# A change to a kernel

A Trainium2 kernel in Tile for eight cores. Each change is traced through the code before it is run; then its result is given, and at the end why.

## The inputs

From the reference program:

~~~python
kernel_name = 'mk_seq_postln_d1_jaxref_r4_c586da'
~~~

The reference program's inputs, by name, type and shape, before any split over the cores:

~~~text
L0_attn_x: bfloat16 [8, 512, 256]
L0_attn_w_qkv: bfloat16 [256, 768]
L0_attn_b_qkv: bfloat16 [768]
L0_attn_w_out: bfloat16 [256, 256]
L0_attn_b_out: bfloat16 [256]
L0_ffn_wqkv: bfloat16 [2, 256, 1536]
L0_ffn_q_scale: bfloat16 [2, 64]
L0_ffn_k_scale: bfloat16 [2, 64]
L0_ffn_wo: bfloat16 [2, 512, 256]
L0_ffn_ln_g: bfloat16 [2, 256]
L0_ffn_ln_b: bfloat16 [2, 256]
L0_ffn_w1: bfloat16 [2, 256, 1364]
L0_ffn_b1: bfloat16 [2, 1364]
L0_ffn_w2: bfloat16 [2, 682, 256]
L0_ffn_b2: bfloat16 [2, 256]
~~~

## The kernel

This version passes the check below. Parts that the changes do not touch are left out, as marked.

~~~python
import random
import ml_dtypes
import numpy as np
from concourse import mybir
F32 = mybir.dt.float32
BF16 = mybir.dt.bfloat16
I32 = mybir.dt.int32
ACT = mybir.ActivationFunctionType
ALU = mybir.AluOpType
AX = mybir.AxisListType
HID = 682
NT = 6
LAST = HID - 5 * 128
def input_shard_spec():
    return {"L0_attn_x": (("core_a", "core_b", "hbm"), None, None)}
def _rope_tables():
    half = np.arange(0, 64, 2, dtype=np.float64)
    inv = 1.0 / 10000.0 ** (half / 64)
    t = np.arange(512, dtype=np.float64)
    fr = t[:, None] * inv[None, :]
    fr = np.concatenate([fr, fr], -1)
    base = (half + 0.4 * 64) / (1.4 * 64)
    power = (t - 256) / 64.0
    sc = base[None, :] ** power[:, None]
    sc = np.concatenate([sc, sc], -1)
    cos, sin = np.cos(fr), np.sin(fr)
    sgn = np.where(np.arange(64) < 32, 1.0, -1.0)[None, :]
    tab = np.stack(
        [
            np.stack([8.0 * cos * sc, cos / sc], 1),
            np.stack([8.0 * sin * sc * sgn, sin / sc * sgn], 1),
        ],
        1,
# ... lines 34 to 38 left out
    def __init__(self, kind):
        self.kind, self.users, self.slot = kind, 0, None
    @property
    def t(self):
        return self.kind.tiles[self.slot]
class Kind:
    def __init__(self, tiles):
        self.tiles = tiles
        self.free = [0.0] * len(tiles)
    def __call__(self):
        return Res(self)
class Op:
    pass
LAT = {"p": 0.22, "s": 0.2, "v": 0.15, "g": 0.15, "x": 0.0, "d": 2.0}
SAFE = 75.0
ENGB = {'p': 0, 's': 0, 'v': 0, 'g': 0, 'x': 0, 'd': 0}
SEED = 393298
FOLD = True
FILL = (0.27, 0.4)
NOISE = 1
WIN = 0.1
TINY = 1e-33
SAME = {"p": 0.0, "s": 0.15, "v": 0.13, "g": 0.1, "x": 0.0, "d": 2.0}
SWITCH = 1.3
SKEW = 0.0
BIAS = {'A0': 11.6, 'A1': 9.1, 'A2': 11, 'A3': 10, 'Q00': 10.1, 'Q01': 0.8, 'Q02': -3.2, 'Q03': 8.9, 'Q10': 8.4, 'Q11': 2, 'Q12': 1, 'Q13': -4.3, 'S00': 11.9, 'S01': 7.7, 'S02': -1.9, 'S03': 7.9, 'S10': 4.4, 'S11': 9.7, 'S12': -2.7, 'S13': 4.6, 'F00': 3, 'F01': -3.3, 'F02': 1, 'F03': 8.8, 'F10': 2.1, 'F11': -8.8, 'F12': -7.7, 'F13': -6.0, 'E': 3.6, 'P': -5.7, 'p': -12.4}
GROUPS = (((0, 1), (2,), (3,)), ((0, 1), (2,), (3,)))
class Graph:
    filler = None
    bias = 0.0
    tag = "P"
    def __init__(self):
        self.ops = []
    def op(self, alts, fn, deps=(), uses=(), tab=None, at=0.0):
        o = Op()
        o.alts, o.fn, o.tab, o.at = alts, fn, tab, at
        o.graph, o.deps = self, [d for d in deps if d is not None and d.graph is self]
        o.uses, o.succ = list(uses), []
        for r in o.uses:
            r.users += 1
        for d in o.deps:
            d.succ.append(o)
        o.nd = len(o.deps)
        o.bias = self.bias
        o.tag = self.tag
        o.end = None
        self.ops.append(o)
        return o
    def run(self):
# ... lines 88 to 101 left out
        while ready:
# ... lines 103 to 135 left out
            (fin, st, sw, e, c), o = best
            slots, taken = [], {}
            for r in o.uses:
                if r.slot is None:
                    k = taken.get(r.kind, 0)
                    slots.append((r, sorted_free[r.kind][k][1]))
                    taken[r.kind] = k + 1
            if e == "p" and self.filler:
                while st - free["p"] >= FILL[1]:
                    avail = sorted((f, i) for i, f in enumerate(self.fill_kind.free) if f is not None and f <= free["p"])
                    if not avail:
                        break
                    z = Op()
                    z.eng, z.start, z.uses, z.deps, z.tag = "p", free["p"], [], [], "z"
                    z.alts, z.bank = {"p": FILL[0]}, avail[-1][1]
                    z.fn = lambda e, z=z: self.filler(z.bank)
# ... lines 152 to 154 left out
                    order.append(z)
            for r, i in slots:
                r.slot = i
                r.kind.free[i] = None
            if sw:
                table = o.tab
            o.eng, o.start, o.end = e, st, st + sw + c
            free[e] = o.end
# ... lines 163 to 168 left out
            for s in o.succ:
                s.nd -= 1
                if s.nd == 0:
                    s.ready_at = {
                        e: max(d.end + (SAME[e] if d.eng == e else LAT[d.eng]) for d in s.deps) for e in s.alts
                    }
                    ready.append(s)
        assert all(o.end is not None for o in self.ops)
        self.makespan = max(o.end for o in order)
        return order
# ... lines 179 to 192 left out
def kernel(tc, ins, outs):
    nc = tc.nc
    out = outs[0]
    from contextlib import ExitStack
    with ExitStack() as ctx:
        const = ctx.enter_context(tc.sbuf_pool(name="const", bufs=1))
        psp = ctx.enter_context(tc.psum_pool(name="psp", bufs=1))
        V, S, G, T = nc.vector, nc.scalar, nc.gpsimd, nc.tensor
        def sb(name, shape, dt=BF16):
            return const.tile(list(shape), dt, name=name)
        g = Graph()
        slow = False
        PS = Kind([psp.tile([128, 512], F32, name=f"bank{i}") for i in range(8)])
        zt_ = const.tile([128, 512], BF16, name="zeros")
        V.memset(zt_[:], 0.0)
        def filler(i):
            T.matmul(PS.tiles[i][:], zt_[:, 0:128], zt_[:], start=True, stop=True)
        g.filler, g.fill_kind = filler, PS
        def slots(name, n, shape, dt=BF16):
            return Kind([sb(f"{name}{i}", shape, dt) for i in range(n)])
        P_A = slots("PA", 6, (128, 4, 512))
        P_B = slots("PB", 8, (128, 2, 2, 128))
        SQ = slots("sq", 4, (128, 8, 64))
        FD = slots("fd", 3, (128, 8, 32), F32)
        QKN = slots("qkn", 6, (128, 8, 64))
        T1 = slots("t1_", 4, (128, 8, 64))
        T2 = slots("t2_", 4, (128, 8, 64))
        SM = slots("sm", 16, (128, 48), F32)
        ZB = slots("zb", 3, (128, 256))
        ZT = slots("zt", 3, (128, 2, 128))
        OB = slots("ob", 4, (128, 8, 64))
        OT = slots("ot", 4, (128, 4, 128))
        HN = slots("hn", 3, (128, 256))
        HT = slots("hnt", 3, (128, 2, 256))
        GL = slots("gl", 4, (128, 256))
        def bank(r, shape, dt=F32):
            n = int(np.prod(shape[1:]))
            ap = r.t[:].bitcast(BF16) if dt == BF16 else r.t[:]
            ap = ap[0 : shape[0], 0:n]
            if len(shape) == 3:
                return ap.rearrange("p (a b) -> p a b", a=shape[1])
            if len(shape) == 4:
                return ap.rearrange("p (a b c) -> p a b c", a=shape[1], b=shape[2])
            return ap
        def evac(e, o, i):
            if e == "v":
                V.tensor_copy(o, i)
            elif e == "s":
                S.activation(o, i, ACT.Copy)
            else:
                G.tensor_copy(o, i)
        def ev_cost(n, engs="vs"):
            c = {"v": 0.08 + n / 960.0, "s": 0.06 + n / 1200.0, "g": 0.2 + n / 1200.0}
            return {e: c[e] for e in engs}
        xw = sb("xw", (128, 4, 256))
        xv = ins["L0_attn_x"][0, :, :].rearrange("(w p) d -> p w d", p=128)
        ident_d = nc.inline_tensor(np.eye(128, dtype=ml_dtypes.bfloat16), name="identc")
        ident = sb("ident", (128, 128))
        wq = sb("wq", (128, 2, 768))
# ... lines 252 to 262 left out
        nc.sync.dma_start(out=xw[:, 1:4, :], in_=xv[:, 1:4, :])
        wqk = sb("wqk", (128, 2, 2, 4, 4, 32))
        V.memset(wqk[:, 0, :, :, :, 16:32], 0.0)
        G.memset(wqk[:, 1, :, :, :, 16:32], 0.0)
        nc.scalar.dma_start(out=wq[:, :, 512:768], in_=wq_v[:, :, 512:768])
        warm = sb("warm", (128, 1), F32)
        V.memset(warm[:], 0.0)
        S.activation(warm[:], warm[:], ACT.Exp)
        bv = sb("bv", (1, 256))
        nc.sync.dma_start(out=bv[:], in_=ins["L0_attn_b_qkv"][512:768].unsqueeze(0))
        wout = sb("wout", (128, 2, 256))
        nc.sync.dma_start(out=wout[:], in_=ins["L0_attn_w_out"][:, :].rearrange("(k p) n -> p k n", p=128))
        bout = sb("bout", (1, 256))
        nc.sync.dma_start(out=bout[:], in_=ins["L0_attn_b_out"][:].unsqueeze(0))
        sh = np.zeros((128, 2, 128), dtype=np.float32)
        for i in range(127):
            sh[i, 0, i + 1] = 1.0
        sh[127, 1, 0] = 1.0
        ki = np.arange(128)[:, None]
        qi = np.arange(128)[None, :]
        mk = np.stack([np.where(ki >= qi, 0.0, -1e30), np.where(ki <= qi, 0.0, -1e30)], 1)
        cc_np = np.concatenate([sh, mk, mk], 1)
        cst_d = nc.inline_tensor(cc_np.astype(ml_dtypes.bfloat16), name="cstc")
        cst = sb("cst", (128, 6, 128))
        shm = cst[:, 0:2, :]
        msk = cst[:, 2:6, :].rearrange("p (a b) n -> p a b n", a=2)
        sel = np.zeros((8, 4, 128))
        for i in range(8):
            sel[i, i % 4, :] = 1.0
        sel_d = nc.inline_tensor(sel.reshape(8, 512).astype(ml_dtypes.bfloat16), name="selc")
        rope_d = nc.inline_tensor(_rope_tables(), name="ropec")
        rope_t = sb("rope", (128, 1024), F32)
        rope = rope_t[:].rearrange("p (w c q d) -> p w c q d", w=4, c=2, q=2)
        every3 = rope_t[:].bitcast(BF16).rearrange("p (r d) -> p r d", r=8)
        LW = []
        for l in range(2):
            w = K()
            w.qks = sb(f"qks{l}", (128, 2, 64))
            nc.sync.dma_start(out=w.qks[:, 0, :], in_=ins["L0_ffn_q_scale"][l, :].partition_broadcast(128))
            nc.sync.dma_start(out=w.qks[:, 1, :], in_=ins["L0_ffn_k_scale"][l, :].partition_broadcast(128))
            w.qkv = sb(f"wqkv{l}", (128, 2, 1536))
            if l == 0:
                nc.sync.dma_start(out=rope, in_=rope_d[:, :, :, :, :])
            nc.sync.dma_start(out=w.qkv[:], in_=ins["L0_ffn_wqkv"][l, :, :].rearrange("(k p) n -> p k n", p=128))
            if l == 0:
                nc.sync.dma_start(out=cst[:], in_=cst_d[:, :, :])
            w.wo = sb(f"wo{l}", (128, 4, 256))
            nc.sync.dma_start(out=w.wo[:], in_=ins["L0_ffn_wo"][l, :, :].rearrange("(k p) n -> p k n", p=128))
            w.lngb = sb(f"lngb{l}", (2, 256))
            nc.sync.dma_start(out=w.lngb[0:1, :], in_=ins["L0_ffn_ln_g"][l, :].unsqueeze(0))
            nc.sync.dma_start(out=w.lngb[1:2, :], in_=ins["L0_ffn_ln_b"][l, :].unsqueeze(0))
            w.b1r = sb(f"b1r{l}", (2, 768))
            G.memset(w.b1r[:, HID:], 0.0)
# ... lines 316 to 322 left out
            nc.sync.dma_start(out=w.w2[0:LAST, 5, :], in_=ins["L0_ffn_w2"][l, 640:HID, :])
            nc.sync.dma_start(out=w.w2[LAST : LAST + 1, 5, :], in_=ins["L0_ffn_b2"][l, :].unsqueeze(0))
            w.tab = sb(f"tab{l}", (128, 4, 2, 2, 64))
            w.hT = sb(f"hT{l}", (128, 1440))
            w.u = sb("u", (128, NT, 512)) if l == 0 else LW[0].u
            w.rT = sb(f"rT{l}", (128, 2, 2))
            w.lgf = sb(f"lgf{l}", (128, 2), F32)
            w.bias = sb(f"bias{l}", (128, 2, NT), F32)
            w.b1c = sb(f"b1c{l}", (128, NT, 2), F32)
            w.w1s = sb(f"w1s{l}", (128, 2, 2 * HID))
# ... lines 333 to 347 left out
        VA = [sb(f"va{w}", (128, 16, 17)) for w in range(4)]
        for w in range(4):
            G.memset(VA[w][:, :, 16:17], 1.0)
        BVA = [[sb(f"bva{l}{w}", (128, 8, 65)) for w in range(4)] for l in range(2)]
# ... lines 352 to 356 left out
        BKT = [[sb(f"bkt{l}{w}", (128, 4, 128)) for w in range(4)] for l in range(2)]
        QT = slots("qt", 4, (128, 4, 128))
        qts = {}
        xs = [[sb(f"x{i + 1}_{w}", (128, 256)) for w in range(4)] for i in range(4)]
        def load(t):
            return g.op({"x": 0.0}, None, at=t)
# ... lines 363 to 366 left out
        L_cst = load(12.5)
# ... lines 368 to 372 left out
        for kt in range(2):
            def f(e, kt=kt):
                (V if e == "v" else G).tensor_copy(
                    wqk[:, kt, :, :, :, 0:16].rearrange("p q t j d -> p (q t j) d"),
                    wq[:, kt, 0:512].rearrange("p (h d) -> p h d", d=16),
                )
            o_wqk.append(g.op({"v": 0.3, "g": 0.6}, f, [L_wqk]))
        def transposes(dst, src, n, deps, engs, src_use=(), dst_use=()):
            r = PS()
            def f(e):
                pt = bank(r, (128, n, 128), BF16)
                s = src()
                for i in range(n):
                    T.transpose(pt[:, i, :], s[:, i * 128 : (i + 1) * 128], ident[:])
# ... lines 387 to 404 left out
        QK = sb("QK", (128, 2, 4, 512))
        def minus_max(nk, mask, qk, deps):
            sm, hn = SM(), HN()
            ops = []
            for j in range(4):
                r = PS()
                def f(e, j=j, r=r):
                    s_ = bank(r, (128, nk, 128))
                    for k in range(nk):
                        m = mask(k)
                        if m is not None:
                            T.matmul(s_[:, k, :], m, ident[:], start=True, stop=False)
                        lhsT, rhs = qk(j, k)
                        T.matmul(s_[:, k, :], lhsT, rhs, start=m is None, stop=True)
                a = g.op({"p": 1.0}, f, deps, [r])
                ops.append(
                    g.op(
                        {"v": 0.6},
                        lambda e, j=j, r=r: V.tensor_reduce(
                            sm.t[:, j : j + 1], bank(r, (128, nk * 128)), AX.X, ALU.max
                        ),
                        [a],
                        [r, sm],
                    )
                )
            hl = lambda: sm.t[:, 16:20].bitcast(BF16)
            def f(e):
                V.tensor_scalar(hl()[:, 0:4], sm.t[:, 0:4], -1.0, None, ALU.mult)
                V.tensor_tensor(sm.t[:, 8:12], sm.t[:, 0:4], hl()[:, 0:4], ALU.add)
                V.tensor_scalar(hl()[:, 4:8], sm.t[:, 8:12], -1.0, None, ALU.mult)
            a = g.op({"v": 0.3}, f, ops, [sm])
            r = PS()
            a = g.op(
                {"p": 0.1}, lambda e: T.transpose(bank(r, (8, 128), BF16), hl(), ident[:]), [a], [sm, r]
            )
            def f(e):
                V.memset(hn.t[:, 0:128], 0.0)
                V.tensor_copy(hn.t[0:8, 0:128], bank(r, (8, 128), BF16))
            g.op({"v": 0.2}, f, [a], [r, hn])
            return hn
# ... lines 445 to 455 left out
                def f(e, q=q, r=r):
                    pp = bank(r, (128, 4, 128))
                    for t in range(4):
                        T.matmul(
                            pp[:, t, :],
                            brow8[:, 16 * q + 4 * t : 16 * q + 4 * t + 4, :].rearrange("o j d -> o (j d)"),
                            ones[:],
                            start=True,
                            stop=False,
                        )
                        for kt in range(2):
                            T.matmul(
                                pp[:, t, :],
                                wqk[:, kt, q, t, :, :].rearrange("p j d -> p (j d)"),
                                xT[:, kt, cols],
                                start=False,
                                stop=kt == 1,
                            )
# ... lines 474 to 482 left out
                def f(e, q=q):
                    src, dst = QK[:, q, :, cols], qk2[w % 2][q]
                    if e == "s":
                        S.activation(dst, src, ACT.Square)
                    else:
                        (V if e == "v" else G).tensor_tensor(dst, src, src, ALU.mult)
# ... lines 489 to 496 left out
            def f(e, r=r):
                pn = bank(r, (128, 8, 4))
                for q in range(2):
                    for t in range(4):
                        T.matmul(pn[:, q * 4 + t, :], qk2[w % 2][q][:, t, :], gmask[:], start=True, stop=True)
# ... lines 502 to 557 left out
        g.bias = 0.0
# ... lines 559 to 562 left out
            def f(e, w=w, r=r):
                for kt in range(2):
                    T.matmul(
                        bank(r, (128, 256)),
                        xT[:, kt, w * 128 : (w + 1) * 128],
                        wq[:, kt, 512:768],
                        start=kt == 0,
                        stop=kt == 1,
                    )
# ... lines 572 to 584 left out
        def f(e, r=r):
            pb = bank(r, (128, 4), BF16)
            for kt in range(2):
                T.transpose(pb[:, 2 * kt : 2 * kt + 1], bv[:, kt * 128 : (kt + 1) * 128], ident[0:1, 0:1])
# ... lines 589 to 598 left out
        def f(e, r=r):
            for kt in range(2):
                T.matmul(bank(r, (1, 256)), bvT[:, kt : kt + 1], wout[:, kt, :], start=kt == 0, stop=kt == 1)
# ... lines 602 to 604 left out
        )
        def layernorm(dst, src, src_use, deps, psum, dst_use=()):
            sm = SM()
            c = [sm]
# ... lines 609 to 630 left out
            def fl(e):
                if e == "v":
                    V.tensor_scalar(dst(), src(), sm.t[:, 8:9], sm.t[:, 16:17], ALU.subtract, ALU.mult)
                else:
                    S.activation(dst(), src(), ACT.Identity, bias=sm.t[:, 20:21], scale=sm.t[:, 16:17])
# ... lines 636 to 642 left out
        def stage_a(w):
# ... lines 644 to 647 left out
            for t0 in range(0, 4, npk):
# ... lines 649 to 660 left out
                pr = P_SLOW() if slow else P_A()
                def fs(e, t0=t0, br=br, nm=nm):
                    if slow:
                        for j in range(4):
                            s_ = bank(br[j], (128, nk, 128))
                            T.matmul(
                                s_,
                                zt_[:, 128 * j : 128 * j + 128],
                                nm.t[:, 0:128].unsqueeze(1).to_broadcast([128, nk, 128]),
                                start=True,
                                stop=False,
                                skip_group_check=True,
                            )
                            T.matmul(
                                s_[:, w, :], ident[:], msk[:, 0, 1, :], start=False, stop=False, skip_group_check=True
                            )
                    for t in range(t0, t0 + npk):
                        for kb in range(nk):
                            for j in range(4):
                                rr = 32 * j
                                T.matmul(
                                    bank(br[j], (128, npk, nk * 128))[:, t - t0, kb * 128 : (kb + 1) * 128],
                                    QK[rr : rr + 32, 1, t, kb * 128 : (kb + 1) * 128],
                                    QK[rr : rr + 32, 0, t, w * 128 : (w + 1) * 128],
                                    start=not slow,
                                    stop=True,
                                    skip_group_check=slow,
                                )
# ... lines 689 to 694 left out
                for j in range(4):
                    def fe(e, j=j, br=br, pr=pr):
                        S.activation(
                            pr.t[:, j, 0 : npk * nk * 128].rearrange("p (t n) -> p t n", t=npk),
                            bank(br[j], (128, npk, nk * 128)),
                            ACT.Exp,
                            scale=0.25,
                        )
                    ex.append(g.op({"s": 0.06 + npk * nk * 128 / 1200}, fe, [sc], [br[j], pr], tab="e"))
                def fa(e, pr=pr):
                    v = pr.t[:, :, 0 : npk * nk * 128].rearrange("p j (t n) -> p j t n", t=npk)
                    for j in range(4) if npk > 1 else (None,):
                        vv = v[:, :, 0, w * 128 :] if j is None else v[:, j, :, w * 128 :]
                        G.affine_select(
# ... lines 709 to 712 left out
                            fill=0.0,
                            base=0,
                            channel_multiplier=-1,
                        )
                af = None if slow else g.op({"g": 0.62 if npk == 1 else 4 * (0.2 + npk * 128 / 1200)}, fa, ex, [pr])
                def fp(e, t0=t0, pr=pr):
                    zp = bank(zr, (128, 16, 17))
                    for t in range(t0, t0 + npk):
                        for j in range(4):
                            for kb in range(nk):
                                c = (t - t0) * nk * 128 + kb * 128
                                T.matmul(
                                    zp[:, 4 * t + j, :],
                                    pr.t[:, j, c : c + 128],
                                    VA[kb][:, 4 * t + j, :],
                                    start=kb == 0,
                                    stop=kb == w,
                                )
                pvs.append(g.op({"p": 0.031 * npk * 4 * nk}, fp, (ex if slow else [af]) + o_VA[0:nk], [pr, zr]))
            sm, zb, zt = SM(), ZB(), ZT()
            n = g.op(
                {"v": 0.15},
                lambda e: V.reciprocal(sm.t[:, 0:16].unsqueeze(2), bank(zr, (128, 16, 17))[:, :, 16:17]),
                pvs,
                [zr, sm],
            )
            n = g.op(
                {"v": 0.34},
                lambda e: V.tensor_tensor(
                    zb.t[:].rearrange("p (h d) -> p h d", d=16),
                    bank(zr, (128, 16, 17))[:, :, 0:16],
                    sm.t[:, 0:16].unsqueeze(2).to_broadcast([128, 16, 16]),
                    ALU.mult,
                ),
# ... lines 747 to 751 left out
            def fo(e):
                po = bank(pr, (128, 256))
                T.matmul(po, e0[:], brow[:], start=True, stop=False)
                T.matmul(po, ident[:], xw[:, w, :], start=False, stop=False)
                for kt in range(2):
                    T.matmul(po, zt.t[:, kt, :], wout[:, kt, :], start=False, stop=kt == 1)
            po = g.op({"p": 0.55}, fo, [tz, o_brow], [pr, zt])
            o_x[0][w] = layernorm(lambda: xs[0][w][:], lambda: bank(pr, (128, 256)), pr, [po], True)
        def prep(l):
            w = LW[l]
            qa = sb(f"qa{l}", (128, 2, 64), F32)
            w.shift = sb(f"shift{l}", (128, 4), F32)
            def two(e):
                return V if e == "v" else G
            c = {"v": 0.1, "g": 0.3}
            o = g.op({"v": 0.14}, lambda e: V.scalar_tensor_tensor(qa[:], w.qks[:], -1.0, w.qks[:], ALU.mult, ALU.max), [L_qks[l]])
            o = g.op(
                {"v": 0.14}, lambda e: V.tensor_tensor(qa[:, :, 0:32], qa[:, :, 0:32], qa[:, :, 32:64], ALU.max), [o]
            )
            o = g.op(
                c, lambda e: two(e).tensor_tensor(qa[:, 0, 0:32], qa[:, 0, 0:32], qa[:, 1, 0:32], ALU.mult), [o]
            )
            o = g.op(
                {"v": 0.1}, lambda e: V.tensor_reduce(w.shift[:, 0:1], qa[:, 0, 0:32], AX.X, ALU.max), [o]
            )
            o = g.op(
                c,
                lambda e: two(e).tensor_scalar(w.shift[:, 1:2], w.shift[:, 0:1], 8.4, -SAFE, ALU.mult, ALU.add),
                [o],
            )
            o = g.op(
                c,
                lambda e: two(e).tensor_scalar(w.shift[:, 2:3], w.shift[:, 1:2], 0.0, -1.0, ALU.max, ALU.mult),
                [o],
            )
            w.msk = sb(f"msk{l}", (128, 2, 2, 128))
            w.o_msk = g.op(
                {"v": 0.3, "g": 0.65},
                lambda e: two(e).tensor_scalar(w.msk[:], msk, w.shift[:, 2:3], None, ALU.add),
                [o, L_cst],
            )
            w.o_tab = []
            for wi in range(4):
                def f(e, wi=wi):
                    for cs in range(2):
                        (V if e == "v" else G).tensor_tensor(
                            w.tab[:, wi, cs, :, :], rope[:, wi, cs, :, :], w.qks[:], ALU.mult
                        )
                w.o_tab.append(g.op({"v": 0.45, "g": 0.8}, f, [L_rope, L_qks[l]]))
            r = PS()
            def f(e, r=r):
                pb = bank(r, (128, 8, 2), BF16)
                for k in range(2):
                    T.transpose(pb[:, k, :], w.lngb[:, k * 128 : (k + 1) * 128], ident[0:2, 0:2])
                for i in range(NT):
                    T.transpose(pb[:, 2 + i, :], w.b1r[:, i * 128 : (i + 1) * 128], ident[0:2, 0:2])
            a = g.op({"p": 0.5}, f, [L_sm[l], L_id], [r])
            def f(e, r=r):
                pb = bank(r, (128, 8, 2), BF16)
                V.tensor_copy(w.rT[:], pb[:, 0:2, :])
                V.tensor_copy(w.lgf[:], pb[:, 0:2, 0])
                V.tensor_copy(w.b1c[:], pb[:, 2:8, :])
            a = g.op({"v": 0.25}, f, [a], [r])
            r2 = PS()
            def f(e):
                pc = bank(r2, (128, 2, NT))
                for ag in range(2):
                    for i in range(NT):
                        c0 = ag * HID + i * 128
                        m = 128 if i < 5 else LAST
                        for kt in range(2):
                            T.matmul(
                                pc[0:m, ag, i : i + 1],
                                w.w1[:, kt, c0 : c0 + m],
                                w.rT[:, kt, 1:2],
                                start=kt == 0,
                                stop=kt == 1,
                            )
            z = g.op({"v": 0.08}, lambda e: V.memset(bank(r2, (128, 2, NT)), 0.0), [a, L_w1[l]], [r2])
            b = g.op({"p": 0.9}, f, [a, L_w1[l], z], [r2])
            w.o_bias = g.op(
                {"v": 0.1},
                lambda e: V.tensor_tensor(
                    w.bias[:], bank(r2, (128, 2, NT)), w.b1c[:].rearrange("p n a -> p a n"), ALU.add
                ),
                [b],
# ... lines 838 to 840 left out
            for kt in range(2):
# ... lines 842 to 849 left out
                )
        o_kT, o_qT, o_bva, o_hT = {}, {}, {}, {}
        def attn_qkv(l, w):
            W = LW[l]
# ... lines 854 to 863 left out
            def proj(r, c, more=()):
                def f(e):
                    for kt in range(2):
                        T.matmul(
                            bank(r, (128, 512)), hl[kt], W.qkv[:, kt, c * 512 : (c + 1) * 512], start=kt == 0, stop=kt == 1
                        )
                return g.op({"p": 0.5}, f, hdeps + [L_wqkv[l]], [r] + list(more))
            tab = W.tab[:, w, :, :, :]
            sm = SM()
            qrs, qns, sqs, bs = [], [], [], []
            for c in range(2):
# ... lines 875 to 884 left out
                )
            def fs(e, c):
                V.tensor_reduce(sm.t[:, 8 * c : 8 * c + 8], sqs[c].t[:], AX.X, ALU.add)
            red = []
# ... lines 889 to 911 left out
            def ss_y_tt():
                return sm.t[:, 0:16], sm.t[:, 16:32], sm.t[:, 32:48]
            def n1(e):
                ss, y, tt = ss_y_tt()
                V.tensor_scalar(ss, ss, 1e-24, None, ALU.max)
            def n2(e):
                ss, y, tt = ss_y_tt()
                V.tensor_scalar(y.bitcast(I32), ss.bitcast(I32), -0.5, float(0x5F3759DF), ALU.mult, ALU.add)
            def n3(e):
                ss, y, tt = ss_y_tt()
                V.scalar_tensor_tensor(tt, y, -0.5, y, ALU.mult, ALU.mult)
            def n4(e):
                ss, y, tt = ss_y_tt()
                V.tensor_tensor(tt, tt, ss, ALU.mult)
            def n5(e):
                ss, y, tt = ss_y_tt()
                V.scalar_tensor_tensor(y, tt, 1.5, y, ALU.add, ALU.mult)
            nw = red
            for f in (n1, n2, n3, n4, n5, n3, n4, n5):
                nw = [g.op({"v": 0.085}, f, nw, [sm])]
            nw = nw[0]
            for c in range(2):
                qr, qn, t1, t2, rr = qrs[c], qns[c], T1(), T2(), PS()
                def fq(e, c=c, qr=qr, qn=qn):
                    V.tensor_tensor(
                        qn.t[:],
                        bank(qr, (128, 8, 64)),
                        sm.t[:, 16 + 8 * c : 24 + 8 * c].unsqueeze(2).to_broadcast([128, 8, 64]),
                        ALU.mult,
                    )
                q = g.op({"v": 0.6}, fq, [nw], [qr, sm, qn])
                def f1(e, c=c, qn=qn, t1=t1):
                    (V if e == "v" else G).tensor_tensor(
                        t1.t[:], qn.t[:], tab[:, 0, c, :].unsqueeze(1).to_broadcast([128, 8, 64]), ALU.mult
                    )
                def f2(e, c=c, qn=qn, t2=t2):
                    for hf in range(2):
                        x, y = hf * 32, (1 - hf) * 32
                        (V if e == "v" else G).tensor_tensor(
                            t2.t[:, :, y : y + 32],
                            qn.t[:, :, x : x + 32],
                            tab[:, 1, c, x : x + 32].unsqueeze(1).to_broadcast([128, 8, 32]),
                            ALU.mult,
                        )
                u1 = g.op({"v": 0.36, "g": 1.1}, f1, [q, W.o_tab[w]], [qn, t1])
                u2 = g.op({"v": 0.45, "g": 1.2}, f2, [q, W.o_tab[w]], [qn, t2])
                def fr(e, t1=t1, t2=t2, rr=rr):
                    rp = bank(rr, (128, 4, 128))
                    t1f = t1.t[:].rearrange("p h d -> p (h d)")
                    t2f = t2.t[:].rearrange("p h d -> p (h d)")
                    for i in range(4):
                        T.matmul(rp[:, i, :], t1f[:, i * 128 : (i + 1) * 128], ident[:], start=True, stop=False)
                        T.matmul(rp[:, i, :], t2f[:, i * 128 : (i + 1) * 128], ident[:], start=False, stop=True)
                m = g.op({"p": 0.5}, fr, [u1, u2], [t1, t2, rr])
                if c == 0:
                    qt = qts[l, w] = QT()
                    ev = g.op(
                        ev_cost(512), lambda e, qt=qt, rr=rr: evac(e, qt.t[:], bank(rr, (128, 4, 128))), [m], [rr, qt]
                    )
                else:
                    dst = BKT[l][w]
                    ev = g.op(
                        ev_cost(512), lambda e, dst=dst, rr=rr: evac(e, dst[:], bank(rr, (128, 4, 128))), [m], [rr]
                    )
                (o_qT if c == 0 else o_kT)[l, w] = ev
            vr = PS()
            a = proj(vr, 2)
            o_bva[l, w] = g.op(
                ev_cost(512),
                lambda e: evac(e, BVA[l][w][:, :, 0:64], bank(vr, (128, 8, 64))),
                [a],
                [vr],
            )
        sums = sb("sums", (128, 2, 4, 8), F32)
        o_sums = []
        def attn_sm(l, w):
            W = LW[l]
            xi = 2 * l
            nb = 1 if w == 0 else 2
            ob, ot, sm, orrs, ns = OB(), OT(), SM(), [], []
            nrm = []
            for gg in range(2):
                nm = None
                if slow:
                    def qk(j, k, gg=gg):
                        i, rr = 2 * gg + j // 2, 64 * (j % 2)
                        return qts[l, w].t[rr : rr + 64, i, :], BKT[l][w + 1 - nb + k][rr : rr + 64, i, :]
                    nm = minus_max(nb, lambda k: msk[:, 0, 2 - nb + k, :], qk, [])
                br = [PS(), PS()]
                pb = [P_B(), P_B()]
                def fs(e, gg=gg, br=br, nm=nm):
                    sc = [bank(b_, (128, 2, 2, 128)) for b_ in br]
                    for e_ in range(2):
                        T.matmul(
                            sc[e_][:, :, 2 - nb :, :],
                            ident[:],
                            (msk if slow else W.msk)[:, :, 2 - nb :, :],
                            start=True,
                            stop=False,
                            skip_group_check=True,
                        )
                        for a in range(2 if slow else 0):
                            for b in range(2 - nb, 2):
                                j = 2 * a + e_
                                T.matmul(
                                    sc[e_][:, a, b, :],
                                    zt_[:, 128 * j : 128 * j + 128],
                                    nm.t[:, 0:128],
                                    start=False,
                                    stop=False,
                                    skip_group_check=True,
                                )
                    for a in range(2):
                        for b in range(2 - nb, 2):
                            for e_ in range(2):
                                rr = 64 * e_
                                T.matmul(
                                    sc[e_][:, a, b, :],
                                    BKT[l][w - 1 + b][rr : rr + 64, 2 * gg + a, :],
                                    qts[l, w].t[rr : rr + 64, 2 * gg + a, :],
                                    start=False,
                                    stop=True,
                                    skip_group_check=True,
                                )
                deps = [o_qT[l, w]] + [o_kT[l, w - 1 + b] for b in range(2 - nb, 2)] + [W.o_msk]
                s = g.op({"p": 0.4 * nb + 0.2}, fs, deps, br + pb + [qts[l, w]] + ([nm] if slow else []))
                ex = []
                for e_ in range(2):
                    def fe(e, e_=e_, br=br, pb=pb):
                        sc = bank(br[e_], (128, 2, 2, 128))
                        if nb == 2:
                            S.activation(pb[e_].t[:], sc, ACT.Exp)
                        else:
                            S.activation(pb[e_].t[:, :, 1, :], sc[:, :, 1, :], ACT.Exp)
                    ex.append(g.op({"s": 0.06 + nb * 256 / 1200}, fe, [s], [br[e_], pb[e_]], tab="e"))
                orr = PS()
                def fp(e, gg=gg, orr=orr, pb=pb):
                    op = bank(orr, (128, 4, 65))
                    for a in range(2):
                        for e_ in range(2):
                            h = 2 * (2 * gg + a) + e_
                            for b in range(2 - nb, 2):
                                T.matmul(
                                    op[:, 2 * a + e_, :],
                                    pb[e_].t[:, a, b, :],
                                    BVA[l][w - 1 + b][:, h, :],
                                    start=b == 2 - nb,
                                    stop=b == 1,
                                )
                p = g.op(
                    {"p": 0.13 * nb + 0.05}, fp, ex + [o_bva[l, w - 1 + b] for b in range(2 - nb, 2)], [orr, ob] + pb
                )
                ssum = sums[:, l, w, 4 * gg : 4 * gg + 4].unsqueeze(2)
                n = g.op(
                    {"v": 0.1},
                    lambda e, orr=orr, ssum=ssum: V.tensor_scalar(
                        ssum, bank(orr, (128, 4, 65))[:, :, 64:65], 1e-36, None, ALU.max
                    ),
                    [p],
                    [orr],
                )
                o_sums.append(n)
                orrs.append(orr)
                ns.append(n)
            rcp = g.op(
                {"v": 0.08},
                lambda e: V.reciprocal(sm.t[:, 0:8], sums[:, l, w, :]),
                ns,
                [sm],
            )
            for gg in range(2):
                nrm.append(
                    g.op(
                        {"v": 0.34},
                        lambda e, gg=gg: V.tensor_tensor(
                            ob.t[:, 4 * gg : 4 * gg + 4, :],
                            bank(orrs[gg], (128, 4, 65))[:, :, 0:64],
                            sm.t[:, 4 * gg : 4 * gg + 4].unsqueeze(2).to_broadcast([128, 4, 64]),
                            ALU.mult,
                        ),
                        [rcp],
                        [orrs[gg], sm, ob],
                    )
                )
            tz = transposes(
                lambda: ot.t[:], lambda: ob.t[:].rearrange("p h d -> p (h d)"), 4, nrm, "vs", [ob], [ot]
            )
            pr = PS()
            def fo(e):
                T.matmul(bank(pr, (128, 256)), ident[:], xs[xi][w][:], start=True, stop=False)
                for i in range(4):
                    T.matmul(bank(pr, (128, 256)), ot.t[:, i, :], W.wo[:, i, :], start=False, stop=i == 3)
            po = g.op({"p": 0.68}, fo, [tz, L_wo[l], o_x[xi][w]], [pr, ot])
            o_x[xi + 1][w] = g.op(
                ev_cost(256), lambda e: evac(e, xs[xi + 1][w][:], bank(pr, (128, 256))), [po], [pr]
            )
        def ffn(l, ws):
            W = LW[l]
            xi = 2 * l + 1
            n = len(ws)
            N = 128 * n
            hnt = HT()
            hd = []
            for k, w in enumerate(ws):
                pr, hn = PS(), HN()
                def fh(e, w=w, pr=pr):
                    ph = bank(pr, (128, 256))
                    x2 = xs[xi]
                    T.matmul(ph[:, 0:128], ident[:], x2[w][:, 0:128], start=True, stop=True)
                    T.matmul(ph[:, 128:256], shm[:, 0, :], x2[w][:, 128:256], start=True, stop=w == 0)
                    if w > 0:
                        T.matmul(ph[:, 128:256], shm[:, 1, :], x2[w - 1][:, 128:256], start=False, stop=True)
                h = g.op({"p": 0.2}, fh, [o_x[xi][w], L_cst] + ([o_x[xi][w - 1]] if w else []), [pr])
                ln = layernorm(lambda hn=hn: hn.t[:], lambda pr=pr: bank(pr, (128, 256)), pr, [h], True, [hn])
                hd.append(
# ... lines 1127 to 1135 left out
                def fu(e, i=i, m=m, pr=pr):
                    pu = bank(pr, (128, 2, N))
                    for ag in (1, 0):
                        c0 = ag * HID + i * 128
                        for kt in range(2):
                            T.matmul(
                                pu[0:m, ag, :],
                                W.w1s[:, kt, c0 : c0 + m],
                                hnt.t[:, kt, 0:N],
                                start=kt == 0,
                                stop=kt == 1,
                            )
# ... lines 1148 to 1174 left out
                def fw(e, w=w, pr=pr):
                    po = bank(pr, (128, 256))
                    T.matmul(po, ident[:], xs[xi][w][:], start=True, stop=False)
                    if l == 1:
                        T.matmul(po, ident[:], xs[0][w][:], start=False, stop=False)
                    for i in range(NT):
                        m = 128 if i < 5 else LAST + 1
                        T.matmul(
                            po, W.u[0:m, i, w * 128 : (w + 1) * 128], W.w2[0:m, i, :], start=False, stop=i == NT - 1
                        )
# ... lines 1185 to 1196 left out
        def layers():
            for l in range(2):
                for w in range(4):
                    g.bias = SKEW * (3 - w)
                    g.tag = f"Q{l}{w}"
                    attn_qkv(l, w)
                    g.tag = f"S{l}{w}"
                    attn_sm(l, w)
                for ws in GROUPS[l]:
                    g.bias = SKEW * (3 - ws[-1])
                    g.tag = f"F{l}{ws[0]}"
                    ffn(l, ws)
# ... lines 1209 to 1212 left out
        g.bias = 0.0
# ... lines 1214 to 1221 left out
        P_SLOW = Kind(P_A.tiles[3:6])
# ... lines 1223 to 1243 left out
        def gather(dst, src, sem):
            inc = cc[0].remote_dma_broadcast_einops(dst, src, remote_sem=sem, repeat="R p f -> S p R f")
            cc[0].wait_inc(sem, inc, acquire=[dst])
        def send(w):
            gather(every[w], mine[w][:], cc[0].sems[w])
        def store(w):
            nc.sync.dma_start(
                out=out[:, w * 128 : (w + 1) * 128, :].rearrange("r p f -> p r f"), in_=every[w]
            )
        def send_op(f, deps):
            o = g.op({"g": 0.4}, f, deps)
            o.is_send = True
            return o
# ... lines 1257 to 1281 left out
        def emit(ops):
            with tc.manual_schedule():
                for o in ops:
                    if o.fn is not None:
                        o.fn(o.eng)
# ... lines 1287 to 1289 left out
        g, slow = Graph(), True
# ... lines 1291 to 1306 left out
~~~

## The check

Each version is built for the chip and then run in the instruction-level simulator with its race detector on. The run must end, and the outputs must be finite and agree with the reference within bounds. A version can fail by a data race, a semaphore race, a deadlock, NaN or inf, wrong values, a read of memory that it has not written, or a refusal by the build. The simulator fills memory that was never written with NaN and refuses most reads of bytes that still belong to an earlier tile. Tile gives a tile its slot at its first write; tiles of one tag take their slots in the order in which the code first writes them, while other ready work may be reordered; a deadlock over slots is found when the kernel is built. The race detector takes semaphore waits and drains, with what follows from them, as order. Queue order serves between TensorE's matmuls and transposes, except in the row-tile case below; on another engine it does not order a compute instruction's write after an earlier compute instruction's read, whatever the distance. It also counts as data races, when nothing orders them, two engines on one PSUM bank and 32-partition quadrant, reads included; two matmuls from different row tiles of one tiling mode into one bank and quadrant; and two Pool instructions in which different Q7 cores both read or both write the same 16 partitions, the cores being counted from each operand's start partition. A wait on an engine's compute instruction covers its earlier compute instructions. Most reads of SBUF or PSUM bytes last written under another tensor's name are refused, padding included.

## Change 1, to the kernel above

~~~diff
--- before.py
+++ after.py
@@ -211,7 +211,7 @@
         def slots(name, n, shape, dt=BF16):
             return Kind([sb(f"{name}{i}", shape, dt) for i in range(n)])
         P_A = slots("PA", 6, (128, 4, 512))
-        P_B = slots("PB", 8, (128, 2, 2, 128))
+        P_B = slots("PB", 5, (128, 2, 2, 2, 128))
         SQ = slots("sq", 4, (128, 8, 64))
         FD = slots("fd", 3, (128, 8, 32), F32)
         QKN = slots("qkn", 6, (128, 8, 64))
@@ -784,12 +784,7 @@
                 lambda e: two(e).tensor_scalar(w.shift[:, 2:3], w.shift[:, 1:2], 0.0, -1.0, ALU.max, ALU.mult),
                 [o],
             )
-            w.msk = sb(f"msk{l}", (128, 2, 2, 128))
-            w.o_msk = g.op(
-                {"v": 0.3, "g": 0.65},
-                lambda e: two(e).tensor_scalar(w.msk[:], msk, w.shift[:, 2:3], None, ALU.add),
-                [o, L_cst],
-            )
+            w.o_shift = o
             w.o_tab = []
             for wi in range(4):
                 def f(e, wi=wi):
@@ -998,19 +993,19 @@
                         return qts[l, w].t[rr : rr + 64, i, :], BKT[l][w + 1 - nb + k][rr : rr + 64, i, :]
                     nm = minus_max(nb, lambda k: msk[:, 0, 2 - nb + k, :], qk, [])
                 br = [PS(), PS()]
-                pb = [P_B(), P_B()]
+                pb = P_B()
                 def fs(e, gg=gg, br=br, nm=nm):
                     sc = [bank(b_, (128, 2, 2, 128)) for b_ in br]
-                    for e_ in range(2):
+                    for e_ in range(2 if slow else 0):
                         T.matmul(
                             sc[e_][:, :, 2 - nb :, :],
                             ident[:],
-                            (msk if slow else W.msk)[:, :, 2 - nb :, :],
+                            msk[:, :, 2 - nb :, :],
                             start=True,
                             stop=False,
                             skip_group_check=True,
                         )
-                        for a in range(2 if slow else 0):
+                        for a in range(2):
                             for b in range(2 - nb, 2):
                                 j = 2 * a + e_
                                 T.matmul(
@@ -1029,21 +1024,38 @@
                                     sc[e_][:, a, b, :],
                                     BKT[l][w - 1 + b][rr : rr + 64, 2 * gg + a, :],
                                     qts[l, w].t[rr : rr + 64, 2 * gg + a, :],
-                                    start=False,
+                                    start=not slow,
                                     stop=True,
-                                    skip_group_check=True,
+                                    skip_group_check=slow,
                                 )
-                deps = [o_qT[l, w]] + [o_kT[l, w - 1 + b] for b in range(2 - nb, 2)] + [W.o_msk]
-                s = g.op({"p": 0.4 * nb + 0.2}, fs, deps, br + pb + [qts[l, w]] + ([nm] if slow else []))
+                deps = [o_qT[l, w]] + [o_kT[l, w - 1 + b] for b in range(2 - nb, 2)]
+                s = g.op({"p": 0.13 * nb + 0.11}, fs, deps, br + [pb, qts[l, w]] + ([nm] if slow else []))
                 ex = []
                 for e_ in range(2):
                     def fe(e, e_=e_, br=br, pb=pb):
                         sc = bank(br[e_], (128, 2, 2, 128))
-                        if nb == 2:
-                            S.activation(pb[e_].t[:], sc, ACT.Exp)
-                        else:
-                            S.activation(pb[e_].t[:, :, 1, :], sc[:, :, 1, :], ACT.Exp)
-                    ex.append(g.op({"s": 0.06 + nb * 256 / 1200}, fe, [s], [br[e_], pb[e_]], tab="e"))
+                        S.activation(
+                            pb.t[:, e_, :, 2 - nb :, :],
+                            sc[:, :, 2 - nb :, :],
+                            ACT.Exp,
+                            bias=0.0 if slow else W.shift[:, 2:3],
+                        )
+                    ex.append(g.op({"s": 0.15 + nb * 256 / 1200}, fe, [s, W.o_shift], [br[e_], pb], tab="e"))
+                def fm(e, pb=pb):
+                    for b in range(2 - nb, 2):
+                        sgn = 2 * b - 1
+                        v = pb.t[:, :, :, b, :].rearrange("p e a n -> p (e a) n")
+                        G.affine_select(
+                            v,
+                            v,
+                            pattern=[[0, 4], [sgn, 128]],
+                            compare_op=ALU.is_ge,
+                            fill=0.0,
+                            base=0,
+                            channel_multiplier=-sgn,
+                        )
+                if not slow:
+                    ex = [g.op({"g": 0.62 * nb}, fm, ex, [pb])]
                 orr = PS()
                 def fp(e, gg=gg, orr=orr, pb=pb):
                     op = bank(orr, (128, 4, 65))
@@ -1053,13 +1065,13 @@
                             for b in range(2 - nb, 2):
                                 T.matmul(
                                     op[:, 2 * a + e_, :],
-                                    pb[e_].t[:, a, b, :],
+                                    pb.t[:, e_, a, b, :],
                                     BVA[l][w - 1 + b][:, h, :],
                                     start=b == 2 - nb,
                                     stop=b == 1,
                                 )
                 p = g.op(
-                    {"p": 0.13 * nb + 0.05}, fp, ex + [o_bva[l, w - 1 + b] for b in range(2 - nb, 2)], [orr, ob] + pb
+                    {"p": 0.13 * nb + 0.05}, fp, ex + [o_bva[l, w - 1 + b] for b in range(2 - nb, 2)], [orr, ob, pb]
                 )
                 ssum = sums[:, l, w, 4 * gg : 4 * gg + 4].unsqueeze(2)
                 n = g.op(
~~~

### Trace

1. Hunks in order.
 - `P_B` goes from 8 slots of (128,2,2,128) to 5 slots of (128,2,2,2,128), bf16.
 - `prep`: `w.msk` and `w.o_msk` go. `w.o_shift = o` names the op that writes `w.shift[:, 2:3]`.
 - `attn_sm`, `fs`: one `pb = P_B()`. The mask matmul into banks `br[0]`, `br[1]` runs only in slow mode, and score matmuls take `start=not slow`, `skip_group_check=slow`. The `o_msk` dependency goes.
 - `fe`: one activation shape, `bias` = 0.0 or `W.shift[:, 2:3]`, and a dependency on `W.o_shift`.
 - New `fm`: Pool `affine_select` in place on `pb`, fast mode only.
 - `fp`: reads `pb.t[:, e_, a, b, :]`. Its uses list carries a single `pb`.

2. Space. The old `P_B` slot is 2·2·128·2 = 1024 B per partition, eight make 8192 B. The two `msk{l}` tiles add 2·1024 = 2048 B, together 10240 B. The new slot is 2048 B, five make 10240 B. Growth is exactly zero.

3. Do removed names survive? In the printed code `w.msk` and `w.o_msk` were read only by `fs` and by `deps` in `attn_sm`; both reads are edited away. The raw `msk`, a view of `cst`, is still used in slow mode. Parts of lines 1209 to 1306 and of `prep` are left out, so a further use there cannot be excluded.

4. Is `o` the right op at `w.o_shift = o`? The last assignment above it is the `tensor_scalar` whose output is `w.shift[:, 2:3]`, with scalars 0.0 and -1.0. In slow mode `Graph.op` keeps only dependencies with `d.graph is self`, so an op of the other graph is dropped without error, and the slow bias is the constant 0.0. The slice `W.shift[:, 2:3]` is F32 [128,1], a per-partition pointer operand of the kind the Trainium skill gives ACTIVATE for bias, and `layernorm` passes `sm.t[:, 20:21]` in the same form.

5. PSUM bits without the mask matmul. Take w=1, gg=0: nb=2, a in 0..1, b in 0..1, e_ in 0..1. Each target `sc[e_][:, a, b, :]` is 128 columns and gets exactly one matmul, with start and stop true. The Trainium skill's PSUM page says a first matmul clears bits over the whole 2 KiB bank but not data, then overwrites. The second matmul of the same bank clears bits of the first block, yet nothing accumulates onto that block again, so the data stay. Groups open and close in one instruction, so a group check finds none open. In slow mode `start=False` follows the mask's `start=True`, as before.

6. Row tiles. For e_=0, `rr`=0; for e_=1, `rr`=64: two row tiles of 64 rows. They write `br[0]` and `br[1]`, which are two `Res` used by one op; `taken` picks k=0 then k=1 from `sorted_free`, so two distinct banks. Concurrent matmuls therefore never share a bank.

7. Earlier contents of such a bank: could an old matmul of a different row tile still be writing it? A bank that carried scores was read by `S.activation` before it is reused, and Tile orders the new write after that read, which itself followed the old write. A filler matmul has no reader, but it uses all 128 rows of `zt_`; it is a full-array matmul and not another 64-row tile of the same mode. The full-array matmul before 64-row ones is also the shape the slow branch here keeps, where `ident` precedes them in the same bank. No row tile pair is left.

8. Is everything that the activation reads written? For w=0, nb=1, `2 - nb`=1: the input is `sc[:, :, 1:, :]`, that is (a,1) for a=0,1, and both were written by the loop over b in range(1,2). The output is `pb.t[:, e_, :, 1:, :]`. For w=3, nb=2: the slice begins at 0 and all four blocks are written. Input and output are both [128,2,nb,128], three free dimensions. `fm` for nb=1 touches only b=1, over both e and a, after both `fe` ops through `ex`. `fp` reads only b=1. Nothing unwritten is read.

9. Operand of `fm`. Strides of `pb` in elements: e 512, a 256, b 128, n 1. Fixing b, `(e a)` merges because 512 = 2·256, giving [128,4,128]. The pattern counts 4 and 128 match. Pool works in SBUF here, not PSUM, so the engine is legal; the tile is bf16, as the stage A select's `P_A` tile is.

10. Mask sense. The score has keys on partitions (`BKT` is stationary) and queries on columns. The old mask b=0 kept `ki >= qi`, b=1 kept `ki <= qi`. New: b=1 has sgn=1, value n - p >= 0, so p <= n. b=0 has sgn=-1, value p - n >= 0, so p >= n. The two agree, equality included, on the assumption that the select keeps the input where the comparison holds, which stage A's `channel_multiplier=-1` form with `fill=0.0` shares.

11. Shift. Before, `W.msk` = msk + shift entered the sum ahead of the exponential. Now exp(score + shift), with ScalarE applying scale 1 and the bias; algebraically the same for kept entries.

12. Does the exponential now see large masked scores? The rope table scales q by sc and k by 1/sc, with base from 25.6/89.6 = 0.286 upward. In the diagonal block a future key gives at most 0.286^(-127/64), near 12. Normed vectors then give at worst about 8·12 = 96 with unit scales, past the 88.7 of fp32 exp. That needs both vectors to align on the lowest frequencies; for 64 spread components the weighted sum has a spread of a few units, so about 20 at the far corner. exp(20) fits bf16. Even an infinity would be replaced by `fill=0.0` before `fp`, since select does not multiply. In the b=0 block query positions exceed key positions, so the weight is below one. Drawn scales are not printed, so a small doubt remains.

13. Ordering around Pool. `fe` (ACT) writes, `fm` (Pool) reads and writes, `fp` (PE) reads: three engines, with Tile tracking the tile's accesses, and `ex` rebinds to `fm` so emission order is right. The two selects of one `fm` cover disjoint b, start at partition 0, and each Q7 core keeps its own 16 partitions. A later `fe` on a reused slot waits on `fp`'s reads under Tile.

14. Lifetime of slots. `pb` is used by s, two ex, fm and p; it is held from s to p. Five slots against the former four pairs leaves more room. Bank use is unchanged in count: two `br`, then `orr`. The greedy order changes with the new costs, and part of `run` is left out, so a stall cannot be fully excluded, although nothing printed points to one.

15. Weighing. No fault closed as real. The riskiest new access is the unmasked exponential followed by in-place `affine_select`; it is closed by `fill=0.0` with `channel_multiplier=-sgn` and by `ex` feeding `fp`. Remaining doubts are the unseen scheduler and the size of masked scores. The forecast is that this version passes.

Verdict before the run: it passes the check (chance of passing: 82 in 100).

### Result

The version produced NaN or inf.

~~~text
concourse.bass_interp.WorkerFailure: Worker process crashed during simulation: 2 (exit code 1)
Worker 2 raised bass_rust.NonfiniteError: dt.float32@bank4_104_set:[[512, 128], [1, 512]]_acted has 1 nonfinite elements, 0.00152587890625%
~~~

## Trying a fix

Worker 2 reports one nonfinite element among the 128 x 512 results, named `_acted`, of an activation on bank 4: 1/65536 is the printed 0.0015 percent. The array fits the full-bank `fe`. The change removed `W.msk` before the exponential, so future keys in block b=1 reach `ACT.Exp` raw. Their rope factor rises to 0.286^(-127/64), near 12, while `w.shift` bounds only kept scores, 8.4 times the scale product, to `SAFE`. A larger score overflows at about 88.7, and the message comes before `fm` can fill it with 0.0, which step 12 counted on. A repair must bound shifted scores before the exponential without changing kept ones. A larger shift could sink kept sums, so a Vector add and minimum at `SAFE` is chosen. Stage A's rope-free exponential is unchanged.

~~~diff
--- before.py
+++ after.py
@@ -1033,4 +1033,8 @@
                 ex = []
                 for e_ in range(2):
+                    def fc(e, e_=e_, br=br):
+                        sc = bank(br[e_], (128, 2, 2, 128))[:, :, 2 - nb :, :]
+                        V.tensor_scalar(sc, sc, W.shift[:, 2:3], SAFE, ALU.add, ALU.min)
+                    cl = s if slow else g.op({"v": 0.13 + nb * 256 / 960}, fc, [s, W.o_shift], [br[e_]])
                     def fe(e, e_=e_, br=br, pb=pb):
                         sc = bank(br[e_], (128, 2, 2, 128))
@@ -1039,7 +1043,6 @@
                             sc[:, :, 2 - nb :, :],
                             ACT.Exp,
-                            bias=0.0 if slow else W.shift[:, 2:3],
                         )
-                    ex.append(g.op({"s": 0.15 + nb * 256 / 1200}, fe, [s, W.o_shift], [br[e_], pb], tab="e"))
+                    ex.append(g.op({"s": 0.06 + nb * 256 / 1200}, fe, [cl], [br[e_], pb], tab="e"))
                 def fm(e, pb=pb):
                     for b in range(2 - nb, 2):
~~~

Every fast exponent is now at most 75, and exp(75) is finite in fp32 and bf16; kept scores are already bounded there, so only masked ones should change. The Vector operation writes only blocks that matmuls wrote, holds the same bank and precedes the activation. No storage is added. The remaining risks are the changed greedy order, the extra Vector instructions and a second fault hidden by the early stop. Chance of passing: 82 in 100.

The patched version passed the check.

The run confirms that bounding the shifted scores cures the overflow; the patched version was not run on a chip. The Pool mask and the single `pb` stay. Given up is the activation's `bias`: each head group gains two Vector passes over its score banks. `fc` also clamps block `b` = 0, which needs no bound. A `-1e30` matmul for `b` = 1 alone would be another place to mend.

## Why change 1 failed

The rule that decides the case comes from the check and its message: a nonfinite activation result is refused where it arises, whatever a later `fill=0.0` does to it. A future key's score is bounded only by 8·12 = 96 times the scale product, and `W.shift` allows for only 8.4 times it. Before the change the `-1e30` in `W.msk` protected the future keys. Block `b` = 0 has a position factor of at most 1.

On a chip the infinity would be overwritten by `fill=0.0` before `fp` reads it, so only the checker objects (not run).

The trace in hindsight. Step 12 reached the place and closed it wrongly. It computed "at worst about 8·12 = 96 with unit scales, past the 88.7", then replaced that bound by an assumed spread, "about 20 at the far corner", though no printed line limits the scores so. It also took the product of q and k scales, which multiplies the 96, as 1 and left the drawn scales as "a small doubt", while `8.4, -SAFE` in `prep` shows that the kernel's own bound covers only position factors near 1.

Its fallback, "Even an infinity would be replaced by `fill=0.0`", is true of the output but not of the check. Step 15 repeats the error when it counts `fill=0.0` among the things that close the unmasked exponential.

It further said the large factor needs the "lowest frequencies"; `half` = 0 has the smallest base and `inv` = 1, the highest frequency. Step 11's "algebraically the same for kept entries" was true and left the dropped entries to step 12. Steps 2, 9 and 10 hold.

To carry over. When a mask moves from before an exponential to after it, bound the masked scores too, with the position factors and learned scales, and compare with fp32 exp's limit. A later fill does not excuse an infinite activation result under a check that looks at each activation's result.
